# A change to a kernel

A Trainium2 kernel in raw Bass. Each change is traced through the code before it is run; then its result is given, and at the end why.

## The inputs

From the reference program:

~~~python
kernel_name = 'mk_gnn_preln_d4_gnn_r32_6f862b'
~~~

The reference program's inputs, by name, type and shape:

~~~text
x: float32 [3125, 256]
src: int32 [50000]
dst: int32 [50000]
edge_type_2: int32 [50000]
edge_type_8: int32 [50000]
L0_gnn_Wp1: float32 [256, 256]
L0_gnn_bp1: float32 [256]
L0_gnn_Wm1: float32 [256, 512]
L0_gnn_bm1: float32 [256]
L0_gnn_Wm2: float32 [256, 512]
L0_gnn_bm2: float32 [256]
L0_gnn_Wm3: float32 [256, 512]
L0_gnn_bm3: float32 [256]
L0_gnn_ln2_g: float32 [256]
L0_gnn_ln2_b: float32 [256]
L0_gnn_ln3_g: float32 [256]
L0_gnn_ln3_b: float32 [256]
L1_gnn_w_in: float32 [256, 256]
L1_gnn_b_in: float32 [256]
L1_gnn_wq: float32 [3, 256, 256]
L1_gnn_wk: float32 [3, 256, 256]
L1_gnn_wv: float32 [3, 256, 256]
L1_gnn_wp: float32 [3, 256, 256]
L1_gnn_bp: float32 [3, 256]
L2_gnn_W_rel: float32 [2, 256, 256]
L2_gnn_b_rel: float32 [2, 256]
L2_gnn_W_ih: float32 [1024, 256]
L2_gnn_b_ih: float32 [1024]
L2_gnn_b_hh: float32 [1024]
L2_gnn_W1: float32 [128, 256]
L2_gnn_b1: float32 [128]
L2_gnn_W2: float32 [128, 128]
L2_gnn_b2: float32 [128]
L2_gnn_W3: float32 [256, 128]
L2_gnn_b3: float32 [256]
L3_gnn_weight: float32 [8, 256, 256]
L3_gnn_sl_w: float32 [256, 256]
L3_gnn_sl_b: float32 [256]
~~~

## The kernel

This version passes the check below. Parts that the changes do not touch are left out, as marked.

~~~python
from contextlib import ExitStack
import concourse.bass as bass
from concourse import mybir
F32 = mybir.dt.float32
BF16 = mybir.dt.bfloat16
I32 = mybir.dt.int32
ALU = mybir.AluOpType
ACT = mybir.ActivationFunctionType
AX_X = mybir.AxisListType.X
P = 128
N = 3125
E = 50000
D = 256
K2 = D // P
TILES = -(-E // P)
BLOCKS = -(-N // P)
NODES = BLOCKS * P
RING = 16
OHS = 8
STEPS = -(-(TILES + BLOCKS - 1) // 32) * 32
SLOTS = 24
TEAMS = SLOTS // 4
TURNS = -(-TILES // 4)
PICKED = list(range(37, TILES - 5, 12))
QUADS = -(-BLOCKS // 4)
SPAD = 512
CHUNKS = SPAD // P
assert TILES <= SPAD and STEPS <= SPAD
CHUNK = 16
NCHUNK = STEPS // CHUNK
AHEAD = 48
LAG = 32
# ... lines 33 to 38 stand in the diff
PART_AT = [0, 8, 15, 20, BLOCKS - 1, BLOCKS]
ROW = D + 1
EPS = 1e-5
RESET = -2e38
LOW = -1e30
SM_EPS = 1e-9
LAYERS = 3
REL2, REL8 = 2, 8
WIDES = 4
GATE_GROUPS = [[0]] + [[1 + 4 * q + k for k in range(4)] for q in range((BLOCKS - 1) // 4)]
GROUPS = [
    [("Wp1", 2, 256), ("Wm1", 4, 256), ("Wm2", 4, 256), ("Wm3", 4, 256), ("w_in", 2, 256)],
    [("wq", 2, 256), ("wk", 2, 256), ("wv", 2, 256), ("wp", 2, 256)],
    [("rel0", 2, 256), ("rel1", 2, 256)],
    [("typ", 2, REL8 * 256), ("self", 2, 256)],
    [("ih_i", 2, 256), ("ih_g", 2, 256), ("ih_o", 2, 256), ("W1", 2, 128), ("W2", 1, 128)],
    [("W3", 1, 256)],
]
BIASES = ["br_0", "br_1", "bi", "bg", "bo", "hi", "hg", "ho", "b1", "b2"]
ROWS = ["bp1", "bm1", "bm2", "bm3", "ln2_g", "ln2_b", "ln3_g", "ln3_b", "b_in", "bp_0", "bp_1", "bp_2", "br_0", "br_1", "b3", "slb"]
def plan():
    s = [("start",), ("embed",), ("runs", "max", 1), ("runs", "max", 2), ("runs", "max", 3)]
    for layer in range(LAYERS):
        s += [("project", layer), ("attention", layer)]
    s += [("relate",), ("runs", "rel"), ("runs", "typ")]
    return s
def made(s):
    each = {"embed": {"turned": 1, "mm": 1, "centred": 1, "bn": 1, "rows": 1},
            "project": {"turned": 1, "mm": 1, "out": 1},
            "attention": {"turned": 1, "mm": 1, "out": 1, "rows": 1},
            "relate": {"turned2": 1, "centred": 1, "bn": 1}}
    each = dict(each.get(s[0], {}))
    if s[0] == "runs":
        each = {1: {"turned": 1, "mm": 2, "out": 2, "rows": 1},
                2: {"turned": 1, "turned2": 1, "mm": 2, "out": 2, "bn": 1, "rows": 1},
                3: {"turned": 1, "turned2": 2, "mm": 2, "out": 2, "bn": 1, "centred": 1, "rows": 1},
                "rel": {"turned": 1, "turned2": 1, "bn": 1, "centred": 1},
                "typ": {"mm": 1, "out": 1, "rows": 1}}[s[2] if s[1] == "max" else s[1]]
# ... lines 77 to 83 stand in the diff
            return ctx.enter_context(nc.sbuf_tensor(name, shape, dt))
        def sem(name):
            return ctx.enter_context(nc.semaphore(name))
        X = sb("X", [P, BLOCKS, D])
        HC = sb("HC", [P, 2 * K2 * NODES])
        flatH = HC[:, 0:K2 * NODES]
        flatC = HC[:, K2 * NODES:]
        H = flatH.rearrange("p (b d) -> p b d", d=D)
        H_cols = flatH.rearrange("p (c n) -> p c n", c=K2)
        B_cols = sb("B", [P, K2, NODES])
        flatB = B_cols[:].rearrange("p c n -> p (c n)")
        B = flatB.rearrange("p (b d) -> p b d", d=D)
        AM = sb("AM", [P, BLOCKS * ROW + BLOCKS * P])
        A = AM[:, 0:BLOCKS * D].rearrange("p (b d) -> p b d", d=D)
        A2 = HC[:, 2 * K2 * NODES - BLOCKS * ROW:].rearrange("p (b r) -> p b r", r=ROW)
        G = AM[:, 0:3 * BLOCKS * D // 2].bitcast(BF16).rearrange("p (b s d) -> p b s d", s=3, d=D)
        flatX = X[:].rearrange("p b d -> p (b d)")
        W = sb("W", [P, max(sum(k * m for _, k, m in g) for g in GROUPS)])
        Wfold = sb("Wfold", [P, 2, K2, D])
        bias = sb("bias", [P, len(BIASES), K2])
        brow = sb("brow", [P, 4, D])
        bias_parts = sb("bias_parts", [P, D], BF16)
        ones_parts = sb("ones_parts", [P, P], BF16)
# ... lines 107 to 114 stand in the diff
        stage_out = work[:, TRS * D:].rearrange("p (k d) -> p k d", d=D)
        weighted_hot = ring[:].rearrange("p (k e) -> p k e", e=P)
        hots = W[:, 2048:2048 + HOTS * P // 2].bitcast(BF16).rearrange("p (k e) -> p k e", e=P)
        agg_cols = work[:, 0:3 * D].rearrange("p (k d) -> p k d", d=D)
        hotT = work[:, 0:OHS * P // 2].bitcast(BF16).rearrange("p (k e) -> p k e", e=P)
        apart = work[:, 1024:2048].rearrange("p (h k e) -> p h k e", h=2, k=4)
        junk = work[:, 512:768]
        row_in = work[0:CHUNK, 768:1792].rearrange("p (h a e) -> p h a e", h=2, a=4)
        run_max = work[0:CHUNK, 1792:1920]
        node_max = work[0:CHUNK, 1920:2048]
        exp_arg = work[0:CHUNK, 2048:2048 + P + 1]
        exp_out = work[0:CHUNK, 2180:2180 + P + 1]
        rescale = work[0:CHUNK, 2312:2312 + CHUNK]
        carry_in = work[0:CHUNK, 2330:2331]
        ident = sb("ident", [P, P])
        identb = sb("identb", [P, P], BF16)
        ones = sb("ones", [P, P])
        epsc = sb("epsc", [P, 1])
# ... lines 133 to 138 left out
        idx_src = sb("idx_src", [P, SPAD], I32)
        dloc = sb("dloc", [P, SPAD])
        run_idx = {n: sb(f"run_{n}", [P, TILES], I32) for n in ("max", "rel", "typ")}
        node_id = sb("node_id", [P, BLOCKS])
        far_src = sb("far_src", [P, 3, P], I32)
        run_rst = sb("run_rst", [P, TILES])
        span_rst = sb("span_rst", [P, P])
        end_at = sb("end_at", [P, BLOCKS], I32)
        first_at = sb("first_at", [P, 1], I32)
# ... lines 148 to 151 left out
        blk = sb("blk", [1, SPAD], I32)
        rowhas = sb("rowhas", [1, SPAD])
        carry = sb("carry", [1, SPAD + 2])
# ... lines 155 to 158 left out
        edge_int = AM[:, 11 * SPAD:15 * SPAD].bitcast(I32).rearrange("p (a c e) -> p a c e", a=4, e=P)
        scratch = AM[:, 16 * SPAD:17 * SPAD]
        counts = AM[:, 17 * SPAD:17 * SPAD + 32]
        small = AM[:, 17 * SPAD + 32:17 * SPAD + 224].rearrange("p (j b) -> p j b", b=32)
        bound = AM[:, 17 * SPAD + 224:17 * SPAD + 224 + BLOCKS + 1]
        ge2 = AM[:, 17 * SPAD + 256:17 * SPAD + 256 + BLOCKS]
        bound_i = AM[:, 17 * SPAD + 288:17 * SPAD + 288 + 2 * (BLOCKS + 1)].bitcast(I32).rearrange("p (a b) -> p a b", a=2)
        where = AM[:, 17 * SPAD + 352:17 * SPAD + 352 + 2 * CHUNKS].rearrange("p (a c) -> p a c", a=2)
        has_col = AM[:, 17 * SPAD + 368:17 * SPAD + 368 + CHUNKS]
        first_loc = AM[:, 17 * SPAD + 376:17 * SPAD + 376 + CHUNKS]
        rows4 = ring[:].rearrange("p (c a e) -> p c a e", c=CHUNKS, a=4)
        attr = AM[:, 0:4 * SPAD].rearrange("p (a s) -> p a s", a=4)
        diag = AM[:, 4 * SPAD:6 * SPAD].rearrange("p (a s) -> p a s", a=2)
        row128 = AM[:, 6 * SPAD:7 * SPAD]
        pick = AM[:, 7 * SPAD:11 * SPAD].rearrange("p (c s) -> p c s", c=CHUNKS)
        run_dst = AM[:, 11 * SPAD:11 * SPAD + TILES].bitcast(I32)
        run_hi = AM[:, 12 * SPAD:12 * SPAD + 4 * TURNS]
        run_lo = AM[:, 13 * SPAD:13 * SPAD + 4 * TURNS]
        lo_hot = AM[:, 14 * SPAD:15 * SPAD].bitcast(BF16).rearrange("p (h k e) -> p h k e", h=2, k=4)
        hi_hot = AM[:, 15 * SPAD:15 * SPAD + 128].bitcast(BF16).rearrange("p (h k e) -> p h k e", h=2, k=4)
        nodes = AM[:, 15 * SPAD + 128:15 * SPAD + 448].rearrange("p (j b) -> p j b", b=32)
        far_row = AM[:, 16 * SPAD:16 * SPAD + P]
        node_ge = AM[:, 16 * SPAD + P:16 * SPAD + 2 * P]
        span_diag = AM[:, 16 * SPAD + 2 * P:16 * SPAD + 3 * P]
        first_rst = AM[:, 17 * SPAD:17 * SPAD + TILES]
        first_ge = AM[:, 18 * SPAD:18 * SPAD + TILES]
        first_col = AM[:, 18 * SPAD + 400:18 * SPAD + 402]
        quads = ring[:].rearrange("p (g k e) -> p g k e", g=4, k=4)
        load_int = ring[:, 0:4 * TILES].bitcast(I32).rearrange("p (a j) -> p a j", a=4)
        load_f = ring[:, 4 * TILES:5 * TILES]
# ... lines 189 to 204 left out
        gate = {g: AM[:, 2048 + 1024 * i:3072 + 1024 * i].rearrange("p (c e) -> p c e", c=K2) for i, g in enumerate(("i", "g", "o"))}
# ... lines 206 to 216 left out
        for i, g in enumerate(GROUPS):
# ... lines 218 to 224 left out
        def bias_of(name, c):
            return bias[:, BIASES.index(name), c:c + 1]
        def row_of(name):
            return bias_rows[ROWS.index(name)]
# ... lines 229 to 232 left out
        x_in = [sem(f"x_in{k}") for k in range(PARTS)]
# ... lines 234 to 254 left out
        tabled = sem("tabled")
# ... lines 256 to 280 left out
        far_in = [sem(f"far_in{k}") for k in range(3)]
# ... lines 282 to 295 left out
        landed = [sem(f"landed{k}") for k in range(AHEAD)]
# ... lines 297 to 316 left out
        attended = sem("attended")
        attend_added = sem("attend_added")
        expanded = sem("expanded")
        cleared = sem("cleared")
        stored = sem("stored")
        block = ctx.enter_context(nc.Block())
        def before(n, kinds):
            return sum(1 for s in PLAN[:n] if s[0] in kinds)
        def past(n, what):
            return sum(made(s).get(what, 0) for s in PLAN[:n])
        def tables(n):
            return sum(1 for s in PLAN[:n] if s[0] == "embed" or s[:2] == ("runs", "max") or s[0] == "attention" and s[1] < LAYERS - 1)
        def columns(s, k, upto=TILES):
            return sum(1 for j in range(k, upto, SLOTS) if j not in picked_in(s)) if k < SLOTS else 0
        def own_bank(s, b):
            return (0, 1, 3, 4)[b % 4] if s[2] > 1 else b % 2
        def picks_first(s, i):
            return sum(1 for j in picked_in(s) if 4 * (s[2] - 1) * (i - 1) + 3 > j - 12)
        def picks_before(n):
            return sum(len(picked_in(s)) for s in PLAN[:n])
# ... lines 337 to 343 stand in the diff
        def begin(eng, n):
            eng.wait_ge(stage_done, n)
        def loads(s):
            return {"embed": 1, "project": 2, "relate": 5}[s[0]] + (s[1] if s[0] == "project" else 0) if s[0] != "runs" else \
                (1 if s[1] == "max" else 8)
        def weights_in(eng, n):
            eng.wait_ge(weighted, 16 * loads(PLAN[n]))
        def bias_rows_in(eng, count):
# ... lines 352 to 357 stand in the diff
                skip_runtime_bounds_check_because="the table is cut to the last block")[1]
            return regs
        @block.gpsimd
        def _(pool):
            pool.memset(ones[:], 1.0)
            pool.memset(epsc[:], EPS)
            pool.memset(carry[:], LOW)
            pool.memset(tri[:], 1.0)
            pool.memset(ident[:], 0.0).then_inc(consts, 1)
            pool.iota(iota_row[:], pattern=[[1, P]], base=0, channel_multiplier=0,
                      allow_small_or_imprecise_dtypes=True)
            pool.iota(tail[:], pattern=[[P, CHUNKS]], base=0, channel_multiplier=1,
                      allow_small_or_imprecise_dtypes=True)
            pool.wait_ge(consts, 1)
            pool.affine_select(out=tri[:], in_=tri[:], compare_op=ALU.is_ge, fill=0.0, base=0,
                               pattern=[[1, P]], channel_multiplier=-1)
            pool.affine_select(out=ident[:], in_=ident[:], compare_op=ALU.not_equal, fill=1.0, base=0,
                               pattern=[[-1, P]], channel_multiplier=1).then_inc(consts, 1)
            pool.wait_ge(consts, 2)
            pool.memset(ones_parts[:], 1.0)
            pool.iota(node_id[:], pattern=[[P, BLOCKS]], base=0, channel_multiplier=1,
                      allow_small_or_imprecise_dtypes=True)
            pool.tensor_copy(identb[:], ident[:]).then_inc(consts, 1)
            for n, s in enumerate(PLAN):
                if s[0] == "attention":
                    layer = s[1]
                    pool.wait_ge(tabled, 16 * PARTS * tables(n))
# ... lines 385 to 390 stand in the diff
                            held(t)[:, 0:D], None, table,
                            bass.IndirectOffsetOnAxis(ap=idx_src[:, t:t + 1], axis=0)).then_inc(landed[t % AHEAD], 16)
                elif s[0] == "runs":
                    src = {"max": table, "rel": table_rel, "typ": table_typ}[s[1]]
                    m = before(n, ("runs",))
                    if s[1] == "max":
                        pool.wait_ge(tabled, 16 * PARTS * tables(n))
                        pool.wait_ge(loaded, 16 * 6)
                    elif s[1] == "rel":
                        pool.wait_ge(rel_tabled[0], 16 * REL2 * 4)
                        pool.wait_ge(rel_tabled[1], 16 * REL2 * 2)
                    else:
                        begin(pool, n)
                        for k in range(WIDES):
                            pool.wait_ge(wided[k], 16 * (len(range(k, BLOCKS, WIDES)) + (3 if k == (BLOCKS - 1) % WIDES else 0)))
                    for j in range(TILES):
                        k, g = j % SLOTS, j // 4
                        if j >= SLOTS and j % 4 == 0:
                            pool.wait_ge(written[g % TEAMS], 16 * (drained(n, g % TEAMS) + g // TEAMS))
                            pool.wait_ge(pooled, m * TILES + j - SLOTS + 5)
                        if j in picked_in(s):
                            continue
                        pool.indirect_dma_start(
                            run_slot(k), None, src,
                            bass.IndirectOffsetOnAxis(ap=run_idx[s[1]][:, j:j + 1], axis=0)).then_inc(landed[k], 16)
# ... lines 416 to 418 left out
                    pool.indirect_dma_start(
                        first_row, None, prefix[0:TILES * P], bass.IndirectOffsetOnAxis(ap=first_at[:, 0:1], axis=0)).then_inc(first_in, 16)
# ... lines 421 to 423 left out
                    for b in range(BLOCKS):
                        pool.indirect_dma_start(
                            B[:, b, :], None, prefix,
                            bass.IndirectOffsetOnAxis(ap=end_at[:, b:b + 1], axis=0)).then_inc(landed[b], 16)
        @block.sync
        def _(sp):
            def load(group, to, which=0):
                width = sum(k * m for _, k, m in GROUPS[group])
                sp.dma_start(to[:, 0:width], weights[group][which]).then_inc(weighted, 16)
            def load_row(name, k):
                sp.dma_start(brow[:, k, :], row_of(name)).then_inc(brow_in, 16)
            def write_table(n, rows):
                to = table.rearrange("(b p) d -> p b d", p=P)
                for i in range(PARTS):
                    part_of = slice(PART_AT[i], PART_AT[i + 1])
                    sp.wait_ge(rows_made, past(n, "rows") + PART_AT[i + 1])
                    sp.dma_start(to[:, part_of, :], rows[:, part_of, :]).then_inc(tabled, 16)
                    if PLAN[n] == ("runs", "max", 3):
                        sp.dma_start(stash[:, part_of, :], X[:, part_of, :]).then_inc(stashed, 16)
            for n, s in enumerate(PLAN):
                if s[0] == "start":
                    sp.dma_start(X[:, 0:TRS, :], xN[:, 0:TRS, :]).then_inc(x_in[0], 16)
# ... lines 446 to 448 left out
                    for k in range(1, PARTS):
                        sp.dma_start(X[:, TRS * k:TRS * (k + 1), :], xN[:, TRS * k:TRS * (k + 1), :]).then_inc(x_in[k], 16)
                    for a, part_in in enumerate((load_int[:, 0], load_int[:, 1], run_idx["max"][:], load_int[:, 2], load_int[:, 3])):
                        sp.dma_start(part_in, runs[a]).then_inc(loaded, 16)
                    sp.dma_start(bias[:], biases).then_inc(loaded, 16)
                    sp.wait_ge(rows_ready, 1)
                    sp.dma_start(prefix[TILES * P + P:TILES * P + P + 1], zero_row).then_inc(stored, 16)
                elif s[0] == "embed":
                    write_table(n, A)
                elif s[0] == "runs":
                    begin(sp, n)
                    m = before(n, ("runs",))
                    if m == 0:
                        sp.wait_ge(tabled, 16 * PARTS)
                        sp.wait_ge(stored, 16)
                        sp.dma_start(run_dst, runs[0]).then_inc(edges_in, 16)
# ... lines 465 to 478 left out
                    grid = prefix[0:TILES * P].rearrange("(p j) d -> p j d", j=TILES)
                    far = 0
                    for g in range(TURNS):
                        while far < len(picked_in(s)) and picked_in(s)[far] // 4 - 10 <= g:
                            if far >= 3:
                                sp.wait_ge(quad_made, QUADS * (picks_before(n) + far - 2))
                            sp.dma_start(far_src[:, far % 3, :], picks[far:far + 1, :].to_broadcast([P, P])).then_inc(far_in[far % 3], 16)
                            far += 1
                        size = min(4, TILES - 4 * g)
                        if m == 0 and g == 29:
                            sp.wait_ge(hist_done, TURNS)
                            for a in range(4):
                                sp.dma_start(edge_int[:, a], edges[a].rearrange("(c p e) -> p c e", c=CHUNKS, e=P)).then_inc(edges_in, 16)
                        rows = flatC[:, g % TEAMS * 4 * D:(g % TEAMS * 4 + size) * D].rearrange("p (j d) -> p j d", d=D)
                        sp.wait_ge(pooled, m * TILES + 4 * g + size)
                        sp.dma_start(grid[:, 4 * g:4 * g + size, :], rows).then_inc(written[g % TEAMS], 16)
                    sp.wait_ge(fix_made, m + 1)
                    sp.dma_start(prefix[TILES * P:TILES * P + P], fixed_row).then_inc(fixed, 16)
# ... lines 497 to 502 stand in the diff
                        to = table_typ.rearrange("(b p r) d -> b p (r d)", p=P, r=REL8)
                        for b in range(BLOCKS - 1):
                            sp.wait_ge(wide_out, 4 * (b + 1))
                            sp.dma_start(to[b], wide(b % WIDES)).then_inc(wided[b % WIDES], 16)
                        for k in range(4):
                            sp.wait_ge(wide_out, 4 * (BLOCKS - 1) + k + 1)
                            sp.dma_start(to[BLOCKS - 1][:, 512 * k:512 * (k + 1)],
                                         wide((BLOCKS - 1) % WIDES)[:, 512 * k:512 * (k + 1)]).then_inc(wided[(BLOCKS - 1) % WIDES], 16)
                    else:
                        for i in range(PARTS):
# ... lines 513 to 519 stand in the diff
                    if s[1] == LAYERS - 1:
                        load_row("br_0", 2)
                        load_row("br_1", 3)
                    sp.wait_ge(folded, s[1] + 1)
                    if s[1] < LAYERS - 1:
                        load(1, W[:], s[1] + 1)
                    else:
# ... lines 527 to 538 stand in the diff
                        for k in (2, 3, 4, 0, 1):
                            if k == 2:
                                sp.wait_ge(attended, LAYERS * STEPS - AHEAD // 2 - 8)
                            elif k == 0:
                                sp.wait_ge(attended, LAYERS * STEPS)
                            sp.dma_start(X[:, TRS * k:TRS * (k + 1), :], stash[:, TRS * k:TRS * (k + 1), :]).then_inc(x_in[k], 16)
                elif s[0] == "relate":
                    begin(sp, n)
                    for first, last in ((0, 5), (5, 10), (10, 15), (15, 20), (20, 24), (24, 25)):
                        sp.wait_ge(rel_made, last)
                        half, at = first // TRS % 2, first % TRS
                        for r in range(REL2):
                            to = table_rel[r * NODES:(r + 1) * NODES, :].rearrange("(b p) d -> p b d", p=P)
                            sp.dma_start(to[:, first:last, :], rel_rows[:, half, at:at + last - first, r, :]).then_inc(rel_tabled[half], 16)
        @block.scalar
        def _(act):
            def root(n, b, second=False):
                if second:
                    act.wait_ge(bn2_made, b + 1)
# ... lines 558 to 561 left out
            for n, s in enumerate(PLAN):
# ... lines 563 to 578 left out
                elif s[0] == "runs" and s[1] == "max":
                    begin(act, n)
                    def distances(x):
                        c, g = x // QUADS, x % QUADS
                        act.wait_ge(far_in[c % 3], 16 * (far_before(n, c % 3) + c // 3 + 1))
# ... lines 584 to 586 left out
                        for b in range(4 * g, min(4 * g + 4, BLOCKS)):
                            last = nc.scalar.activation(apart[:, z % 2, b % 4, :], far_src[:, c % 3, :], ACT.Abs, bias=node_id[:, b:b + 1], scale=-1.0)
# ... lines 589 to 668 left out
                elif s[0] == "attention":
                    begin(act, n)
                    layer = s[1]
                    t0, q0, c0 = layer * STEPS, layer * (STEPS // 4), layer * NCHUNK
# ... lines 673 to 682 left out
                    def weigh(u):
                        act.wait_ge(cols_in, c0 + u // CHUNK + 1)
                        if u >= RING:
                            act.wait_ge(attended, t0 + u - RING + 1)
# ... lines 687 to 698 left out
                    for t in range(WHOLE + BLOCKS + 4):
                        if t % 4 == 1 and t // 4 + 1 < STEPS // 4:
# ... lines 701 to 703 left out
                        if WEIGH <= t < STEPS + WEIGH:
# ... lines 705 to 741 left out
                elif s == ("runs", "rel"):
# ... lines 743 to 825 left out
        def _(pe):
# ... lines 827 to 837 left out
            for n, s in enumerate(PLAN):
# ... lines 839 to 858 left out
                elif s[0] == "project":
                    begin(pe, n)
                    weights_in(pe, n)
                    for f, (a, b) in enumerate((("wq", "wk"), ("wv", "wp"))):
# ... lines 863 to 881 left out
                elif s[0] == "runs":
                    begin(pe, n)
                    m = before(n, ("runs",))
# ... lines 885 to 920 left out
                    if s[1] == "max":
                        wide_w = wview[f"Wm{s[2]}"]
                        def pick_rows(c):
                            x = picks_before(n) + c
                            if c >= 2:
                                pe.wait_ge(pooled, m * TILES + PICKED[c - 2] + 1)
# ... lines 927 to 956 left out
                    pe.wait_ge(pooled, (m + 1) * TILES)
                    tail_row = run_slot((TILES - 1) % SLOTS)
# ... lines 959 to 965 left out
                    if s[1] == "max":
                        for i in range(BLOCKS + 6):
                            if i < BLOCKS:
                                pe.wait_ge(landed[i], 16 * (landings(n, i) + columns(s, i) + 1))
# ... lines 970 to 995 left out
                    elif s[1] == "rel":
                        def turn_ends(b):
                            pe.wait_ge(landed[b], 16 * (landings(n, b) + columns(s, b) + 1))
# ... lines 999 to 1079 left out
                elif s[0] == "attention":
                    begin(pe, n)
                    layer = s[1]
                    t0, q0, c0 = layer * STEPS, layer * (STEPS // 4), layer * NCHUNK
                    pe.wait_ge(cleared, layer + 1)
# ... lines 1085 to 1101 left out
                    def attend(u):
# ... lines 1103 to 1105 left out
                        nc.tensor.matmul(PS[:, 3 + u % 3, 0:ROW], weighted_hot[:, u % RING, :], held(u),
                                         start=True, stop=True).then_inc(attended, 1)
# ... lines 1108 to 1124 left out
                    def turn_sums(b):
                        pe.wait_ge(attend_added, t0 + (TILES + b if b < BLOCKS - 1 else STEPS))
                        if b == 0:
                            pe.wait_ge(scored, t0 + STEPS)
# ... lines 1129 to 1131 left out
                    def project_sums(b):
# ... lines 1133 to 1135 left out
                        else:
                            pe.wait_ge(hot_in, q0 + STEPS // 4)
# ... lines 1138 to 1140 left out
                    for t in range(WHOLE + BLOCKS + 2):
                        if t < STEPS and t % CHUNK == 0:
                            blocks = block_regs(pe, t, CHUNK)
                        if t % 4 == 0 and t // 4 + 1 < STEPS // 4:
                            turn_hots(t // 4 + 1)
                        if t < STEPS:
                            expand(t, blocks[t % CHUNK])
                        if CHUNK <= t < STEPS + CHUNK:
                            softmax_part(t // CHUNK - 1, t % CHUNK)
                        if LAG <= t < STEPS + LAG:
# ... lines 1151 to 1187 left out
        def _(dve):
# ... lines 1189 to 1213 left out
            def centre(n, b, rows, to, freed, second=False):
                if freed:
                    dve.wait_ge(turned2 if PLAN[n][0] != "embed" else turned, freed)
# ... lines 1217 to 1222 left out
            def prepare():
                dve.wait_ge(edges_in, 16)
                hi_i = first_rst.bitcast(I32)
# ... lines 1226 to 1230 left out
                link(V.tensor_copy(run_hi[:, 0:TILES], hi_i))
                link(V.tensor_copy(first_ge, run_dst))
                yield
                link(V.scalar_tensor_tensor(run_lo[:, 0:TILES], run_hi[:, 0:TILES], -float(P), first_ge, ALU.mult, ALU.add))
                yield
                for g in range(TURNS):
                    lo_at, hi_at = (v[:, 4 * g:4 * g + 4].rearrange("p (k o) -> p k o", o=1) for v in (run_lo, run_hi))
                    row = iota_row[:].rearrange("p (o e) -> p o e", o=1)
                    if g >= 2:
                        dve.wait_ge(hist_done, g - 1)
                    V.tensor_tensor(lo_hot[:, g % 2], row.to_broadcast([P, 4, P]), lo_at.to_broadcast([P, 4, P]), ALU.is_equal)
                    V.tensor_tensor(hi_hot[:, g % 2, :, 0:BLOCKS], row[:, :, 0:BLOCKS].to_broadcast([P, 4, BLOCKS]),
# ... lines 1243 to 1267 left out
                link(V.tensor_scalar(far_row, iota_row[:], float(TILES), None, ALU.mult))
# ... lines 1269 to 1273 left out
                link(V.scalar_tensor_tensor(cross, at_p, float(TILES), begun, ALU.mult, ALU.is_gt))
                link(V.scalar_tensor_tensor(upto, at_p, float(TILES * P), el, ALU.add, ALU.subtract))
# ... lines 1276 to 1280 left out
                link(V.tensor_scalar(upto, el, -1.0, float(TILES * P + P), ALU.mult, ALU.add))
# ... lines 1282 to 1292 left out
                link(V.scalar_tensor_tensor(first_col[:, 0:1], tail[:, 0:1], float(TILES), first_col[:, 1:2], ALU.mult, ALU.add))
# ... lines 1294 to 1355 left out
                link(V.tensor_scalar(where[:, 0, :], where[:, 0, :], float(TILES - 1), None, ALU.min))
# ... lines 1357 to 1372 left out
                link(V.tensor_copy(idx_src[:], PS[:, 2, :]))
# ... lines 1374 to 1401 left out
            for n, s in enumerate(PLAN):
# ... lines 1403 to 1407 left out
                elif s[0] == "embed":
# ... lines 1409 to 1413 left out
                    for i in range(BLOCKS + 1):
                        if i < BLOCKS:
                            if i % TRS == 0:
                                dve.wait_ge(x_in[i // TRS], 16)
# ... lines 1418 to 1426 left out
                    bi, hi = BIASES.index("bi"), BIASES.index("hi")
# ... lines 1428 to 1430 left out
                    link(V.scalar_tensor_tensor(load_f, load_int[:, 2], float(NODES), run_idx["max"][:], ALU.mult, ALU.add))
# ... lines 1432 to 1434 left out
                elif s[0] == "runs":
                    begin(dve, n)
                    m = before(n, ("runs",))
# ... lines 1438 to 1446 left out
                    def inside():
                        if m == 0:
                            for _ in prepare():
# ... lines 1450 to 1477 left out
                    for j in range(TILES):
                        k = j % SLOTS
                        if j in picked_in(s):
                            dve.wait_ge(picked, picks_before(n) + PICKED.index(j) + 1)
                            fresh = PS[:, (2, 5)[PICKED.index(j) % 2], 0:D]
                        else:
                            dve.wait_ge(landed[k], 16 * (landings(n, k) + columns(s, k, j + 1)))
# ... lines 1485 to 1487 left out
                        else:
                            dve.wait_ge(pooled, m * TILES + j)
                            V.scalar_tensor_tensor(run_slot(k), run_slot((j - 1) % SLOTS), run_rst[:, j:j + 1], fresh,
                                                   fade, join).then_inc(pooled, 1)
                        if m == 0 or j % 4 == 3:
                            next(work_inside, None)
                    for _ in work_inside:
# ... lines 1495 to 1586 left out
                                for b in GATE_GROUPS[q + 1]:
                                    add_last(b)
                                for b in GATE_GROUPS[q + 1][:3]:
                                    give(b)
                            if q + 2 < groups:
                                cell(q + 2)
                                mix(q + 2)
                            if q + 1 < groups:
                                for b in GATE_GROUPS[q + 1][3:]:
                                    give(b)
                    else:
                        for b in range(BLOCKS):
                            dve.wait_ge(landed[b], 16 * (landings(n, b) + columns(s, b) + 1))
                            dve.wait_ge(mm_out, o0 + BLOCKS)
                            V.scalar_tensor_tensor(X[:, b, :], B[:, b, :], rdeg[:, b:b + 1], X[:, b, :], ALU.mult, ALU.add).then_inc(rows_made, 1)
                elif s[0] == "project":
                    begin(dve, n)
                    p0 = s[1] * BLOCKS
# ... lines 1605 to 1610 stand in the diff
                    def rest(b):
                        dve.wait_ge(high_made, p0 + b + 1)
                        if b >= TRS:
                            dve.wait_ge(low_made, p0 + b - TRS + 1)
                        V.tensor_tensor(stage_out[:, b % TRS, :], PS[:, b % 2, 0:D], G[:, b, 0, :], ALU.subtract).then_inc(mm_out, 1)
                    def low(b):
                        dve.wait_ge(mid_made, p0 + b + 1)
                        V.tensor_tensor(G[:, b, 2, :], stage_out[:, b % TRS, :], G[:, b, 1, :], ALU.subtract).then_inc(low_made, 1)
                    for i in range(BLOCKS + 2):
                        if i < BLOCKS:
                            rest(i)
                        if 0 <= i - 2 < BLOCKS:
                            low(i - 2)
                        if 0 <= i - 1 < BLOCKS:
                            b = i - 1
                            if b == 0:
                                dve.wait_ge(tabled, 16 * PARTS * tables(n))
                                bias_rows_in(dve, 14 if s[1] == LAYERS - 1 else 10 + s[1])
                            mark(V.tensor_tensor(B[:, b, :], B[:, b, :], brow[:, 0, :], ALU.add))
                    dve.wait_ge(vec, done[0])
                    dve.wait_ge(low_made, p0 + BLOCKS)
                    dve.sem_inc(stage_done, 1)
                elif s[0] == "attention":
                    begin(dve, n)
                    layer = s[1]
                    t0, q0, c0 = layer * STEPS, layer * (STEPS // 4), layer * NCHUNK
                    r0 = layer * (NCHUNK // 2)
                    def make_hots(q):
                        if q >= HOTS // 4:
                            dve.wait_ge(weighted_made, t0 + 4 * q - HOTS + 4)
                        at = dloc[:, 4 * q:4 * q + 4].rearrange("p (k o) -> p k o", o=1).to_broadcast([P, 4, P])
                        row = iota_row[:].rearrange("p (o e) -> p o e", o=1).to_broadcast([P, 4, P])
                        V.tensor_tensor(hots[:, 4 * q % HOTS:4 * q % HOTS + 4, :], row, at, ALU.is_equal).then_inc(hot_made, 1)
# ... lines 1644 to 1650 stand in the diff
                    def softmax_part(c, k):
                        row = row_in[:, c % 2]
                        if k == 3:
                            dve.wait_ge(score_turned, c0 + c + 1)
                            dve.wait_ge(rows_in[c % 2], 16 * (r0 + c // 2 + 1))
                            dve.wait_ge(node_done, c0 + c)
                            V.tensor_tensor_scan(run_max, row[:, 0, :], sT, LOW, ALU.add, ALU.max).then_inc(run_done, 1)
                        elif k == 5:
                            dve.wait_ge(tail_turned, c0 + c + 1)
                            dve.wait_ge(carried, c0 + c)
                            V.tensor_tensor_scan(carry[0:1, c * CHUNK + 1:(c + 1) * CHUNK + 1], rowhas[0:1, c * CHUNK:(c + 1) * CHUNK], tailT,
                                                 carry[0:1, c * CHUNK:c * CHUNK + 1], ALU.add, ALU.max).then_inc(carried, 1)
                        elif k == 7:
                            dve.wait_ge(carry_turned, c0 + c + 1)
                            dve.wait_ge(arg_ready, c0 + c)
                            V.tensor_copy(carry_in, carryT).then_inc(carry_copied, 1)
                        elif k == 8:
                            dve.wait_ge(carry_copied, c0 + c + 1)
                            V.scalar_tensor_tensor(run_max, row[:, 2, :], carry_in, run_max, ALU.add, ALU.max).then_inc(merged, 1)
                        elif k == 9:
                            dve.wait_ge(merged, c0 + c + 1)
                            V.tensor_tensor_scan(node_max[:, ::-1], row[:, 1, ::-1], run_max[:, ::-1], LOW, ALU.add, ALU.max).then_inc(node_done, 1)
# ... lines 1673 to 1688 left out
                    def take(u, block):
                        dve.wait_ge(attended, t0 + u + 1)
                        dve.wait_ge(cols_in, c0 + u // CHUNK + 1)
                        dve.wait_ge(attend_added, t0 + u)
                        to = A2[:, bass.ds(block, 1), :].rearrange("p o d -> p (o d)")
                        V.scalar_tensor_tensor(to, to, fcol[:, u // CHUNK % 2, u % CHUNK:u % CHUNK + 1], PS[:, 3 + u % 3, 0:ROW],
# ... lines 1695 to 1699 left out
                    def sum_of(b):
                        dve.wait_ge(attend_added, t0 + (TILES + b if b < BLOCKS - 1 else STEPS))
                        sums_in[b] = mark(V.tensor_scalar(rcol[:, b:b + 1], A2[:, b, D:ROW], SM_EPS, None, ALU.add))
# ... lines 1703 to 1709 left out
                    for t in range(WHOLE + BLOCKS + 3):
                        if t < STEPS:
                            score_of(t)
                        if CHUNK <= t < STEPS + CHUNK:
                            softmax_part(t // CHUNK - 1, t % CHUNK)
                        if t % 4 == 1 and (t + 7) // 4 < STEPS // 4:
# ... lines 1716 to 1718 left out
                        if LAG <= t < STEPS + LAG:
# ... lines 1720 to 1723 left out
                            invert_sum(t - WHOLE - 1)
                        if 0 <= t - WHOLE < BLOCKS:
                            sum_of(t - WHOLE)
                elif s[0] == "relate":
                    begin(dve, n)
                    ticks, ready = {}, {}
                    for i in range(BLOCKS + 5):
                        if 0 <= i - 5 < BLOCKS:
                            b = i - 5
                            dve.wait_ge(second_done, b + 1)
                            if b >= 2 * TRS and b % TRS == 0:
                                dve.wait_ge(rel_tabled[b // TRS % 2], 16 * REL2 * (b // (2 * TRS)))
                            V.tensor_tensor(rel_rows[:, b // TRS % 2, b % TRS], PS[:, 3, :].rearrange("p (r d) -> p r d", r=REL2),
                                            brow[:, 2:4, :], ALU.add).then_inc(second_out, 1)
                        if 0 <= i - 1 < BLOCKS:
                            b = i - 1
                            invert(n, b)
                            centre(n, b, X[:, b, :], rel_nodes[:, b % 3, :], u0 + b - 2 if b >= 3 else 0)
# ... lines 1742 to 1748 stand in the diff
                            aggregate(n, b, ticks[b])
def edge_rows(src, dst):
    import numpy as np
    pad = SPAD * P - E
    d = np.concatenate([np.full(1, -1, np.int32), dst, np.full(pad + 1, 9999, np.int32)])
    return np.stack([d[1:-1], d[:-2], d[2:], np.concatenate([src, np.zeros(pad, np.int32)])])
def run_rows(src, dst, type2, type8):
    import numpy as np
    pad = TILES * P - E
    d = np.concatenate([np.full(1, -1, np.int32), dst, np.full(pad, 9999, np.int32)])
    rest = [np.concatenate([a, np.zeros(pad, np.int32)]) for a in (src, type2, type8)]
    return np.stack([d[1:], d[:-1], *rest]).reshape(5, P, TILES)
def picked_rows(rows):
    import numpy as np
    return np.ascontiguousarray(rows[2][:, PICKED].T)
def kernel(**inputs):
    import numpy as np
    import concourse.bacc as bacc
# ... lines 1767 to 1773 left out
    xN = np.zeros((NODES, D), x.dtype)
    xN[:N] = x
    xN = np.ascontiguousarray(xN.reshape(BLOCKS, P, D).transpose(1, 0, 2))
    ih = a["L2_gnn_W_ih"]
    w = [
        group([a["L0_gnn_Wp1"].T, a["L0_gnn_Wm1"].T, a["L0_gnn_Wm2"].T, a["L0_gnn_Wm3"].T,
               a["L1_gnn_w_in"]])[None],
        np.stack([group([a["L1_gnn_wq"][i].T, a["L1_gnn_wk"][i].T, a["L1_gnn_wv"][i].T, a["L1_gnn_wp"][i]]) for i in range(LAYERS)]),
# ... lines 1782 to 1786 left out
    bih, bhh = a["L2_gnn_b_ih"], a["L2_gnn_b_hh"]
    b = [*a["L2_gnn_b_rel"], bih[0:D], bih[2 * D:3 * D], bih[3 * D:], bhh[0:D], bhh[2 * D:3 * D], bhh[3 * D:],
         a["L2_gnn_b1"], a["L2_gnn_b2"]]
    bias = np.zeros((len(b), D), x.dtype)
    for i, v in enumerate(b):
        bias[i, :len(v)] = v
    bias = np.ascontiguousarray(bias.reshape(len(b), K2, P).transpose(2, 0, 1))
    rows = [a["L0_gnn_bp1"], a["L0_gnn_bm1"], a["L0_gnn_bm2"], a["L0_gnn_bm3"], a["L0_gnn_ln2_g"], a["L0_gnn_ln2_b"],
            a["L0_gnn_ln3_g"], a["L0_gnn_ln3_b"], a["L1_gnn_b_in"], *a["L1_gnn_bp"], *a["L2_gnn_b_rel"], a["L2_gnn_b3"], a["L3_gnn_sl_b"]]
    rows = np.ascontiguousarray(np.broadcast_to(np.stack(rows)[:, None, :], (len(rows), P, D)))
    nc = bacc.Bacc("TRN2", target_bir_lowering=False, num_devices=1)
    arrays = {}
    def put(name, v):
        arrays[name] = np.ascontiguousarray(v)
        return nc.dram_tensor(name, v.shape, mybir.dt.from_np(v.dtype), kind="ExternalInput").ap()
    e = put("edges", edge_rows(a["src"], a["dst"]))
    by_run = run_rows(a["src"], a["dst"], a["edge_type_2"], a["edge_type_8"])
    runs, picks = put("runs", by_run), put("picks", picked_rows(by_run))
    args = [e, runs, picks, put("xN", xN), [put(f"w{i}", v) for i, v in enumerate(w)], put("bias_in", bias), put("bias_rows", rows)]
# ... lines 1806 to 1812 stand in the diff
    got = r.results[0]["outN"]
    return np.ascontiguousarray(got.transpose(1, 0, 2).reshape(NODES, D)[:N])
~~~

## The check

Each version is built for the chip and then run in the instruction-level simulator with its race detector on. The run must end, and the outputs must be finite and agree with the reference within bounds. A version can fail by a data race, a semaphore race, a deadlock, NaN or inf, wrong values, a read of memory that it has not written, or a refusal by the build. The simulator fills memory that was never written with NaN and refuses most reads of bytes that still belong to an earlier tile.

## Change 1, to the kernel above

~~~diff
--- before.py
+++ after.py
@@ -33,6 +33,9 @@
 WHOLE = TILES + LAG + 1
 WEIGH = 29
 HOTS = 40
+LONE = [56 + 48 * i for i in range(8)]
+BITE = 32
+A_CHUNK = 43
 FLOOR = 1.9287498479639178e-22
 TRS = 5
 PARTS = BLOCKS // TRS
@@ -77,7 +80,7 @@
     return {k: v * BLOCKS for k, v in each.items()}
 def picked_in(s):
     return PICKED if s[:2] == ("runs", "max") and s[2] > 1 else []
-def gnn_kernel(nc, edges, runs, picks, xN, weights, biases, bias_rows, out, table, table_rel, table_typ, stash, step_rows, prefix):
+def gnn_kernel(nc, edges, runs, picks, xN, weights, biases, bias_rows, out, table, table_rel, table_typ, stash, step_idx, step_rows, prefix):
     PLAN = plan()
     with ExitStack() as ctx:
         def sb(name, shape, dt=F32):
@@ -107,8 +110,11 @@
         ring = sb("ring", [P, RING * P])
         rows_h = HC[:, 0:AHEAD // 2 * ROW].rearrange("p (k r) -> p k r", r=ROW)
         rows_x = flatX[:, 0:AHEAD // 2 * ROW].rearrange("p (k r) -> p k r", r=ROW)
+        spare = sb("spare", [P, 2, ROW])
         def held(t):
             k = t % AHEAD
+            if t in LONE:
+                return spare[:, LONE.index(t) % 2, :]
             return rows_h[:, k, :] if k < AHEAD // 2 else rows_x[:, k - AHEAD // 2, :]
         work = sb("work", [P, 2 * TRS * D])
         stage_in = work[:, 0:TRS * D].rearrange("p (k d) -> p k d", d=D)
@@ -337,7 +343,7 @@
         def far_before(n, k):
             return sum(len(picked_in(s)[k::3]) for s in PLAN[:n])
         def landings(n, k):
-            return (before(n, ("attention",)) * len(range(k, STEPS, AHEAD))
+            return (before(n, ("attention",)) * sum(1 for t in range(k, STEPS, AHEAD) if t not in LONE)
                     + sum(columns(s, k) + (1 if k < BLOCKS else 0) for s in PLAN[:n] if s[0] == "runs"))
         def drained(n, q):
             return before(n, ("runs",)) * len(range(q, TURNS, TEAMS))
@@ -352,6 +358,23 @@
             eng.wait_ge(brow_in, 16 * count)
         def part(b, a):
             return G[:, bass.ds(b, 1), a, :].rearrange("p o d -> p (o d)")
+        def fetch_lone(eng, n):
+            layer = PLAN[n][1]
+            for i, t in enumerate(LONE):
+                eng.wait_ge(x_in[3 + i % 2], 16 * (1 + layer * len(LONE) // 2 + i // 2 + 1))
+                if i >= 2:
+                    eng.wait_ge(attended, layer * STEPS + LONE[i - 2] + 1)
+                for p in range(0, P, BITE):
+                    regs = nc.values_load_multi_w_load_instructions(
+                        far_src[0:1, i % 3, p:p + BITE], engines=(eng.engine,), min_val=0, max_val=NODES - 1,
+                        skip_runtime_bounds_check_because="the indices are the graph's own")[1]
+                    for k in range(BITE):
+                        eng.dma_start(held(t)[p + k:p + k + 1, 0:D], table[bass.ds(regs[k], 1), :]).then_inc(far_in[i % 3], 16)
+                        if p + k == P - 1 and i + 2 < len(LONE):
+                            eng.dma_start(far_src[0:1, (i + 2) % 3, :], step_idx[i + 2:i + 3, :]).then_inc(x_in[3 + i % 2], 16)
+                        yield
+        def lone_in(n, i):
+            return 16 * (far_before(n, i % 3) + P * (PLAN[n][1] * len(range(i % 3, len(LONE), 3)) + i // 3 + 1))
         def block_regs(eng, s, count=RING):
             regs = nc.values_load_multi_w_load_instructions(
                 blk[0:1, bass.ds(s, count)], engines=(eng.engine,), min_val=0, max_val=BLOCKS - 1,
@@ -385,6 +408,8 @@
                     for t in range(STEPS):
                         if layer == 0 and t == AHEAD // 2:
                             pool.wait_ge(stashed, 16 * PARTS)
+                        if t in LONE:
+                            continue
                         if t >= AHEAD:
                             pool.wait_ge(attended, layer * STEPS + t - AHEAD + 1)
                         pool.indirect_dma_start(
@@ -497,6 +522,8 @@
                     if m == 0:
                         sp.wait_ge(rows_ready, 2)
                         sp.dma_start(step_rows.rearrange("(c q) a e -> q c a e", q=P), rows4).then_inc(stored, 16)
+                        with nc.allow_non_contiguous_dma(reason="one index a row, once"):
+                            sp.dma_start(step_idx.rearrange("c p -> p c"), idx_src[:, LONE[0]::AHEAD][:, 0:len(LONE)]).then_inc(stored, 16)
                     if s[1] == "max":
                         write_table(n, B if s[2] == 3 else A)
                     elif s[1] == "rel":
@@ -513,7 +540,7 @@
                             part_of = slice(PART_AT[i], PART_AT[i + 1])
                             sp.wait_ge(rows_made, past(n, "rows") + PART_AT[i + 1])
                             sp.dma_start(out[:, part_of, :], X[:, part_of, :]).then_inc(stored, 16)
-                        sp.wait_ge(stored, 16 * (2 + PARTS))
+                        sp.wait_ge(stored, 16 * (3 + PARTS))
                 elif s[0] == "project":
                     begin(sp, n)
                     load_row(f"bp_{s[1]}", 0)
@@ -527,12 +554,18 @@
                         load(2, W[:])
                 elif s[0] == "attention":
                     begin(sp, n)
-                    sp.wait_ge(stored, 32)
+                    sp.wait_ge(stored, 48)
                     chunks = before(n, ("attention",)) * NCHUNK
+                    sp.wait_ge(tabled, 16 * PARTS * tables(n))
+                    for i in range(2):
+                        sp.dma_start(far_src[0:1, i, :], step_idx[i:i + 1, :]).then_inc(x_in[3 + i % 2], 16)
+                    lone = fetch_lone(sp, n)
                     for c in range(NCHUNK):
                         if c >= 2:
                             sp.wait_ge(weights_turned, chunks + c - 1)
                         sp.dma_start(row_in[:, c % 2], step_rows[c * CHUNK:(c + 1) * CHUNK]).then_inc(rows_in[c % 2], 16)
+                        for _ in range(A_CHUNK):
+                            next(lone, None)
                     if s[1] < LAYERS - 1:
                         write_table(n, B)
                     else:
@@ -1605,6 +1638,7 @@
                     V.memset(A2, 0.0)
                     if s[1] == 0:
                         V.memset(rows_h[:, :, D:ROW], 1.0)
+                        V.memset(spare[:, :, D:ROW], 1.0)
                         dve.wait_ge(stashed, 16 * PARTS)
                         link(V.memset(rows_x[:, :, D:ROW], 1.0))
                     dve.sem_inc(cleared, 1)
@@ -1644,7 +1678,10 @@
                     def score_of(t):
                         k = t % AHEAD
                         dve.wait_ge(expanded, t0 + t + 1)
-                        dve.wait_ge(landed[k], 16 * (landings(n, k) + t // AHEAD + 1))
+                        if t in LONE:
+                            dve.wait_ge(far_in[LONE.index(t) % 3], lone_in(n, LONE.index(t)))
+                        else:
+                            dve.wait_ge(landed[k], 16 * (landings(n, k) + t // AHEAD + 1))
                         dve.wait_ge(scored, t0 + t)
                         V.tensor_tensor_reduce(junk, PS[:, t % 3, 0:D], held(t)[:, 0:D], 1.0, 0.0, ALU.mult, ALU.add,
                                                score[:, t // CHUNK % 2, t % CHUNK:t % CHUNK + 1]).then_inc(scored, 1)
@@ -1742,7 +1779,7 @@
                         if i < BLOCKS:
                             b = i
                             if b % TRS == 0:
-                                dve.wait_ge(x_in[b // TRS], 32)
+                                dve.wait_ge(x_in[b // TRS], 32 + (8 * LAYERS * len(LONE) if b // TRS >= 3 else 0))
                             ready[b] = mark(V.tensor_tensor(X[:, b, :], X[:, b, :], B[:, b, :], ALU.add))
                             dve.wait_ge(vec, ready[b])
                             ticks[b] = stats(n, b, X[:, b, :])
@@ -1806,7 +1843,7 @@
     args.append(nc.dram_tensor("outN", (P, BLOCKS, D), F32, kind="ExternalOutput").ap())
     for name, shape, dt in (("table", (NODES, D), F32), ("table_rel", (REL2 * NODES, D), F32),
                             ("table_typ", (REL8 * NODES, D), F32), ("stash", (P, BLOCKS, D), F32),
-                            ("step_rows", (SPAD, 4, P), F32), ("prefix", (TILES * P + P + 1, D), F32)):
+                            ("step_idx", (len(LONE), P), I32), ("step_rows", (SPAD, 4, P), F32), ("prefix", (TILES * P + P + 1, D), F32)):
         args.append(nc.dram_tensor(name, shape, dt, kind="Internal").ap())
     gnn_kernel(nc, *args)
     r = run_bass_kernel_spmd(nc, [arrays], core_ids=[0])
~~~

### Trace

1. The hunks, in order.
   - Constants: LONE = 56, 104, ..., 392 (eight steps), BITE = 32, A_CHUNK = 43.
   - A new DRAM tensor `step_idx` (8, 128) I32 and a new argument.
   - A new SBUF tensor `spare` [P, 2, 257]; `held(t)` sends lone steps there.
   - `landings` drops the lone steps.
   - `fetch_lone` and `lone_in` use `far_src` partition 0, `far_in`, `x_in[3]`, `x_in[4]` and `attended`.
   - Pool skips lone steps.
   - SP stores `step_idx` once on `stored`; the final wait becomes 3 + PARTS.
   - SP's attention part waits for 48 and `tabled`, loads two index rows and runs the generator 43 steps per chunk.
   - DVE memsets the ones column of `spare`.
   - `score_of` waits on `far_in` for lone steps.
   - Relate's `x_in` wait grows.

2. Sizes. TILES = 391, BLOCKS = 25, STEPS = 416, NCHUNK = 26. Every lone step has t % 48 = 8, so slot 8 keeps only t = 8 in `range(8, 416, 48)`. `landings(n, 8)` therefore counts 1 per attention, and t = 8 waits for landings + 0 + 1. Later run stages count `landed[8]` through the same function. Other slots keep their counts. Pool's `t == AHEAD // 2` wait at t = 24 precedes the `continue` and is not a lone step. The counts agree.

3. Is `step_idx` filled with the right columns? `idx_src[:, LONE[0]::AHEAD]` over 512 columns gives 56, 104, ..., 488, ten columns, cut to eight. The destination `"c p -> p c"` makes row i hold column LONE[i]. Both sides are [128, 8] I32 with strided last dims: one descriptor per element, about 1024 over 16 engines, far below 65,535 each. `idx_src` is written by `link(V.tensor_copy(idx_src[:], PS[:, 2, :]))` in `prepare`. The increment of `rows_ready` is left out. By then, however, SP has also waited for `pooled` 391 and `fix_made`, and `prepare` advances once per j beside those 391 pooled steps. No fault shows.

4. `stored`: `zero_row` 16, `step_rows` 32, `step_idx` 48. Attention waits for 48 before reading either tensor. The last stage adds PARTS = 5 increments: 16 * 8, as `16 * (3 + PARTS)` says. The earlier `sp.wait_ge(stored, 16)` precedes the second issue in SP program order. Could another wait use 32? None is printed.

5. `x_in`. After the start it is 16. In layer L, i = 0 waits on `x_in[3]` for 16 * (1 + 4L + 0 + 1): 32, 96, 160. Even i issue four loads a layer: 16 + 64L at entry, plus 16, gives 32, 96, 160. For i = 6 in layer 2: 16 * (1 + 8 + 3 + 1) = 208, and twelve loads plus the start give 208. `x_in[4]` is the same for odd i. The load for i + 2 is issued only after the wait for i, so just one is in flight per semaphore. The X reload adds 16: 224. Relate waits for 32 + 8 * 3 * 8 = 224 on parts 3 and 4. It agrees, and the reload follows the exhausted generator.

6. `far_src` slots. Index row i + 2 goes into (i + 2) % 3, last read as row i - 1. SP has loaded those registers and issued the DMAs that use them earlier in its own program. At the next layer slots 0 and 1 were last read for i = 6 and 7, also by SP. The ScalarE readers in the run stages lie behind `begin(sp, n)`. The reads through `values_load` follow the `x_in` wait. Ordered.

7. `far_in`. Each lone step posts 128 DMAs of 16, 2048 in all. `lone_in` for i = 4, layer 1: far_before(n, 1) = 20 (30 picks, 10 per slot, two stages), plus 128 * (3 + 1 + 1). Residue 1 has 1, 4, 7, so three per layer. By that point five groups on this semaphore have been issued (three in layer 0, then 1 and 4): equal. Residue 2 has two per layer, and `len(range(2, 8, 3))` is 2. Could group i + 3 help meet the wait for i? It is issued after `attended` of LONE[i + 1], which needs later scores, and DVE has passed the wait for LONE[i] by then. The whole total is needed, so completion in any order is sound, matching the rule in the Trainium skill's "DMA: Bandwidth & Descriptors" that only the full count proves all data landed. The top value is 16 * (20 + 1152) = 18752; the Trainium skill does not say the ceiling.

8. `spare`. Slot i % 2 is rewritten after `attended` >= layer * 416 + LONE[i - 2] + 1. That increment sits on the matmul reading `held(u)`, whose weights depend on the score, so the DVE read is also over. For i < 2 in later layers the stage boundary separates. DMAs write columns 0:256. Column 256 comes from the memset, before the linked `rows_x` memset on the in-order DVE and `cleared`, for which PE waits. No unwritten byte is read.

9. Does SP lock up? Lone i = 2 starts at generator index 256, inside c = 5 (215 to 257), and waits for step 56 to be attended. PE does that at t = 56 + 32 = 88, where the softmax has reached chunk 4; rows 0 to 5 are already issued. For i = 4: index 512, c = 11, step 152, t = 184, chunk 10; issued. For i = 7: index 896, c = 20, step 296, t = 328, chunk 19; issued. Next rows: row 6 is first needed at t = 115, after 88; row 21 at 355, after 328.

10. The other direction: is each group issued before its score? i = 0 ends at index 127 in c = 2, needing `weights_turned` for chunk 0, whose softmax runs in t = 16 to 31; score 56 follows. i = 1 ends in c = 5, needing chunk 3 (t up to about 79), against 104. i = 4 ends at 639 in c = 14, needing chunk 12 (about 223), against 248. i = 7 ends at 1023 in c = 23, needing chunk 21 (about 367), against 392. About 25 steps remain each time, so the cycle does not close. 43 * 26 = 1118 exceeds 1024, so the generator finishes.

11. Table reads. SP waits for `tabled` of all former tables. The next `write_table` waits for `rows_made`, which follows all scores and so all landings. Every row is a contiguous 1 KiB to one partition, legal on SP.

12. Space in bytes: X 25600, HC 51200, B 25600, AM 38500, W 18432 (group 3: 4608 floats), Wfold 4096, bias 80, brow 4096, parts 768, ring 8192, work 10240, ident to epsc 1284. That is 188088. The index and run tensors through `first_at` add 12604; blk, rowhas and carry add 6152: 206844. `spare` adds 2056: 208900. Usable is about 208 KiB (about 212,800), leaving about 3,900 for the left-out declarations. `tri`, `iota_row` and `tail` take about 1040 of it; the rest is not printed, so the total cannot be closed.

13. Registers: 32 are live on SP at a time. DVE's `take` lags `score_of` by 32 steps and uses block registers, so similar numbers of values may be live there. The Trainium skill does not say the limit.

14. Weighing. The riskiest access is the SP row DMA into `spare`, closed by `eng.wait_ge(attended, layer * STEPS + LONE[i - 2] + 1)` and `lone_in`. Counts, deadlock margins and reuse all close. What remains is the unprinted part of the space and register totals, then any unseen wait on `stored`. The forecast is a pass.

Verdict before the run: it passes the check (chance of passing: 77 in 100).

### Result

The version passed the check. It also gave the right result on a Trainium2 chip.

## Why change 1 passed

A near version failed with a semaphore race:

~~~text
SemaphoreRace: SP (I-12711) waits for semaphore $108 x_in4 >= 32, which can be met by SP (I-12675) (incremented it to 32) and also by SP (I-12676) (incremented it to 48): on hardware the wait may pass after either.
~~~

From that version to this one:

~~~diff
--- before.py
+++ after.py
@@ -362,5 +362,5 @@
             layer = PLAN[n][1]
             for i, t in enumerate(LONE):
-                eng.wait_ge(x_in[4], 16 * (1 + layer * len(LONE) + i + 1))
+                eng.wait_ge(x_in[3 + i % 2], 16 * (1 + layer * len(LONE) // 2 + i // 2 + 1))
                 if i >= 2:
                     eng.wait_ge(attended, layer * STEPS + LONE[i - 2] + 1)
@@ -372,5 +372,5 @@
                         eng.dma_start(held(t)[p + k:p + k + 1, 0:D], table[bass.ds(regs[k], 1), :]).then_inc(far_in[i % 3], 16)
                         if p + k == P - 1 and i + 2 < len(LONE):
-                            eng.dma_start(far_src[0:1, (i + 2) % 3, :], step_idx[i + 2:i + 3, :]).then_inc(x_in[4], 16)
+                            eng.dma_start(far_src[0:1, (i + 2) % 3, :], step_idx[i + 2:i + 3, :]).then_inc(x_in[3 + i % 2], 16)
                         yield
         def lone_in(n, i):
@@ -559,5 +559,5 @@
                     sp.wait_ge(tabled, 16 * PARTS * tables(n))
                     for i in range(2):
-                        sp.dma_start(far_src[0:1, i, :], step_idx[i:i + 1, :]).then_inc(x_in[4], 16)
+                        sp.dma_start(far_src[0:1, i, :], step_idx[i:i + 1, :]).then_inc(x_in[3 + i % 2], 16)
                     lone = fetch_lone(sp, n)
                     for c in range(NCHUNK):
@@ -1780,5 +1780,5 @@
                             b = i
                             if b % TRS == 0:
-                                dve.wait_ge(x_in[b // TRS], 32 + (16 * LAYERS * len(LONE) if b // TRS == 4 else 0))
+                                dve.wait_ge(x_in[b // TRS], 32 + (8 * LAYERS * len(LONE) if b // TRS >= 3 else 0))
                             ready[b] = mark(V.tensor_tensor(X[:, b, :], X[:, b, :], B[:, b, :], ALU.add))
                             dve.wait_ge(vec, ready[b])
~~~

The riskiest place is the fetch of index rows into `far_src`, because two are outstanding when `fetch_lone` starts: rows 0 and 1. SP must not load registers from row 0 before row 0 itself has landed.

In the near version both loads incremented `x_in[4]`, already 16 from the X load. The wait for i = 0 was `16 * (1 + layer * len(LONE) + i + 1)` = 32. The message says that I-12675 (to 32) and I-12676 (to 48) could each meet it; these are the two opening loads, the first two increments of `x_in[4]` after the X load. Row 1 landing first would release the wait, leaving row 0's indices not yet in place.

Here `.then_inc(x_in[3 + i % 2], 16)` gives even and odd rows their own semaphore. Row i + 2 is issued only after the wait for i, so each semaphore has one load in flight. The waits for i = 0, 2, 4, 6 in layer 0 are 32, 48, 64, 80, each reached by one load only. After three layers and the reload both stand at 16 + 192 + 16 = 224, which is `32 + 8 * LAYERS * len(LONE)`.

The rule is the message's, and the Trainium skill's "DMA: Bandwidth & Descriptors" agrees: two DMAs in flight must not share a semaphore when a wait means only one of them.

The trace in hindsight. The forecast was right. Step 5 decided it: "just one is in flight per semaphore", with targets 32, 96, 160 and a final 224, all of which recount. Step 7 closes the same question for `far_in`, where each wait needs the whole total. Step 3 rested on the left-out increment of `rows_ready`, step 12 on unprinted declarations, and step 13 on a guess about registers. The pass settles that the SBUF total fits, that the build finds enough registers, that 18752 is an acceptable semaphore value, and that no unseen wait on `stored` breaks. The chip run gave the right result too.

To carry over. When a change prefetches small DMAs and waits for each one alone, list which are in flight together on each semaphore; any two need separate semaphores unless the wait takes their full total.
